# A change to a kernel

A Trainium2 kernel in Tile. Each change is traced through the code before it is run; then its result is given, and at the end why.

## The inputs

From the reference program:

~~~python
kernel_name = 'mk_sandwich_d1_jaxref_r4_2899e7'
_drawn_inputs = setup_inputs
def setup_inputs(seed: int=0):
    np.random.seed(seed)
    _w = jnp.asarray
    def _L0_attn_setup():
        import jax, jax.numpy as jnp
        import numpy as np
        B, S, DIM, HD = (64, 200, 256, 128)
        BASE = 10000.0
        def _rope(t, cos, sin):
            tr = t[..., 0::2]
            ti = t[..., 1::2]
            rr = tr * cos - ti * sin
            ri = tr * sin + ti * cos
            return jnp.stack([rr, ri], axis=-1).reshape(t.shape)
        key = jax.random.key(seed)
        ks = jax.random.split(key, 5)
        x = jax.random.normal(ks[0], (B, S, DIM), jnp.float32)
        si = DIM ** (-0.5)
        so = HD ** (-0.5)
        wq = jax.random.normal(ks[1], (HD, DIM), jnp.float32) * si
        wk = jax.random.normal(ks[2], (HD, DIM), jnp.float32) * si
        wv = jax.random.normal(ks[3], (HD, DIM), jnp.float32) * si
        wo = jax.random.normal(ks[4], (DIM, HD), jnp.float32) * so
        return {'x': x, 'wq': wq, 'wk': wk, 'wv': wv, 'wo': wo}
    _L0_attn_in = _L0_attn_setup()
    def _L0_ffn_setup():
        import jax, jax.numpy as jnp
        import numpy as np
        EPS = 1e-09
        RMS_EPS = 1e-06
        TOP_K = 2
        LOOPS = 2
        def _rmsnorm(x, w):
            var = jnp.mean(x * x, axis=-1, keepdims=True)
            return x * jax.lax.rsqrt(var + RMS_EPS) * w
        def _swiglu(x, w1, w3, w2):
            h = jax.nn.silu(x @ w1) * (x @ w3)
            return h @ w2
        key = jax.random.key(seed)
        ks = jax.random.split(key, 5)
        B, S, D, F, E = (4, 512, 256, 512, 8)
        z = jax.random.normal(ks[0], (B, S, D), dtype=jnp.float32)
        norm_w = jnp.ones((D,), dtype=jnp.float32)
        router_w = jax.random.normal(ks[1], (D, E), dtype=jnp.float32) * 0.02
        w1 = jax.random.normal(ks[2], (E, D, F), dtype=jnp.float32) * 0.02
        w3 = jax.random.normal(ks[3], (E, D, F), dtype=jnp.float32) * 0.02
        w2 = jax.random.normal(ks[4], (E, F, D), dtype=jnp.float32) * 0.02
        return {'z': z, 'norm_w': norm_w, 'router_w': router_w, 'w1': w1, 'w3': w3, 'w2': w2}
    _L0_ffn_in = _L0_ffn_setup()
    _d = {'L0_attn_x': _L0_attn_in['x'], 'L0_attn_wq': _L0_attn_in['wq'], 'L0_attn_wk': _L0_attn_in['wk'], 'L0_attn_wv': _L0_attn_in['wv'], 'L0_attn_wo': _L0_attn_in['wo'], 'L0_ffn_norm_w': _L0_ffn_in['norm_w'], 'L0_ffn_router_w': _L0_ffn_in['router_w'], 'L0_ffn_w1': _L0_ffn_in['w1'], 'L0_ffn_w3': _L0_ffn_in['w3'], 'L0_ffn_w2': _L0_ffn_in['w2']}
    _x0 = _d['L0_attn_x']
    _d['L0_attn_x'] = jax.random.normal(jax.random.fold_in(jax.random.key(seed), 1), (2, 2048, 256), dtype=_x0.dtype)
    del _x0
    return _d
def setup_inputs(seed=0):
    import zlib
    import numpy as np
    out = dict(_drawn_inputs(seed))
    spreads = {'L0_ffn_norm_w': (1.0, 0.6)}
    factors = {'L0_ffn_router_w': 4.253, 'L0_ffn_w1': 3.705, 'L0_ffn_w3': 3.655, 'L0_ffn_w2': 3.656}
    for name, (base, spread) in spreads.items():
        noise = np.random.default_rng([zlib.crc32(name.encode()), seed]).standard_normal(out[name].shape)
        drawn = base * np.exp(spread * noise) if base else spread * noise
        out[name] = jnp.asarray(drawn.astype(out[name].dtype))
    for name, factor in factors.items():
        out[name] = (out[name] * factor).astype(out[name].dtype)
    return out
~~~

## The kernel

This version passes the check below. Parts that the changes do not touch are left out, as marked.

~~~python
import math
from contextlib import ExitStack
import concourse.bass as bass
import concourse.tile as tile
from concourse import mybir
from concourse._compat import with_exitstack
from concourse.masks import make_identity
F32 = mybir.dt.float32
I32 = mybir.dt.int32
AF = mybir.ActivationFunctionType
ALU = mybir.AluOpType
AX = mybir.AxisListType
PSUM = bass.MemoryType.PSUM
DRAM = bass.MemoryType.DRAM
P = 128
G = 4
LN_EPS = 1e-5
RMS_EPS = 1e-6
TOPK_EPS = 1e-9
LOOPS = 2
TOP_K = 2
@with_exitstack
# ... lines 23 to 38 left out
):
    nc = tc.nc
    B, S, D = x.shape
    HD = wq.shape[0]
    E, _, F = w1.shape
    ND = D // P
    NF = F // P
    TB = G * P
    NT = S // P
    NBS = S // TB
    NB = B * NBS
    SCALE = 1.0 / math.sqrt(HD)
    NX = TOP_K * NT + E - 1
    WE = 2 * ND * F + NF * D
    R = D + E + 4
    C_W, C_ID = D, D + E
    xb = x.rearrange("b s d -> (b s) d").rearrange("(n t p) d -> n p t d", t=G, p=P)
    x2 = x.rearrange("b s d -> (b s) d").rearrange("(n t p) d -> n p t d", t=2, p=P)
    ob = out.rearrange("b s d -> (b s) d").rearrange("(n t p) d -> n p t d", t=2, p=P)
    left = dict(side="left")
    right = dict(side="right")
    const = ctx.enter_context(tc.tile_pool(name="const", bufs=1, **left))
    wpool = ctx.enter_context(tc.tile_pool(name="experts", bufs=1, **left))
    small = ctx.enter_context(tc.tile_pool(name="small", bufs=4, **left))
    dram = ctx.enter_context(tc.tile_pool(name="scratch", bufs=1, space=DRAM))
    att_ctx = ctx.enter_context(ExitStack())
    big = att_ctx.enter_context(tc.tile_pool(name="big", bufs=2, **right))
    x1d = [
        [dram.tile([P, 2, D], F32, name=f"x1d{b}_{i}", tag=f"x1d{b}_{i}") for i in range(NT // 2)]
        for b in range(B)
    ]
    zd = [dram.tile([S + P, D], F32, name=f"zd{b}", tag=f"zd{b}") for b in range(B)]
    def zrows(b, i):
        return zd[b][2 * i * P : 2 * (i + 1) * P, :].rearrange("(t p) d -> p t d", p=P)
    xs_d = [
        [dram.tile([NX * P, R], F32, name=f"xs{b}_{l}", tag=f"xs{b}_{l}") for l in range(LOOPS)]
        for b in range(B)
    ]
    ident = const.tile([P, P], F32, name="ident")
    make_identity(nc, ident)
    neg_half = const.tile([P, NT], F32, name="neg_half")
    nc.vector.memset(neg_half, -0.5)
    order = const.tile([P, E, NT], F32, name="order")
    for e in range(E):
        nc.vector.memset(order[:, e, :], float(E - e))
    ones = const.tile([P, P], F32, name="ones")
    nc.vector.memset(ones, 1.0)
    before = const.tile([P, P], F32, name="before")
    nc.gpsimd.affine_select(
        out=before,
        in_=ones,
        pattern=[[1, P]],
# ... lines 91 to 95 left out
    steps = const.tile([P, E, NT], F32, name="steps")
    for t in range(NT):
        nc.vector.memset(steps[:, :, t], float(t * P))
    tiles_i = const.tile([P, NX, E], F32, name="tiles_i")
    for i in range(NX):
        nc.vector.memset(tiles_i[:, i, :], float(i))
    token = const.tile([P, NT, 1], I32, name="token")
    nc.gpsimd.iota(token[:, :, 0], pattern=[[P, NT]], base=0, channel_multiplier=1)
    nw = const.tile([P, D], F32, name="nw")
    csum = const.tile([P, E], F32, name="csum")
    woT = const.tile([P, D + E], F32, name="woT")
    mvs = [const.tile([P, 3, NT, 2], F32, name=f"mvs{b}") for b in range(B)]
    rds = [const.tile([P, 3, NT], F32, name=f"rds{b}") for b in range(B)]
    yw = [const.tile([P, NT, E], F32, name=f"yw{b}") for b in range(B)]
    wr = const.tile([P, ND, E], F32, name="wr")
    p_v = ctx.enter_context(tc.tile_pool(name="values", bufs=2, **left))
    wall = wpool.tile([P, E, WE], F32, name="wall")
    def rsqrt(dst, src, eps):
        n = dst.shape[1]
        v = small.tile([P, G], F32, tag="rs_v", name="rs_v")
        nc.vector.tensor_scalar_add(v[:, :n], src, eps)
        nc.gpsimd.tensor_tensor(dst, v[:, :n], neg_half[:, :n], ALU.pow)
    def ln_stats(src, n, kept=None):
        st = small.tile([P, G, 6], F32, tag="ln_st", name="ln_st")
        if kept is None:
            mv = small.tile([P, G, 2], F32, tag="ln_mv", name="ln_mv")
            rstd = small.tile([P, G], F32, tag="ln_rstd", name="ln_rstd")
        else:
            b, k, t0 = kept
            mv = mvs[b][:, k, t0 : t0 + n, :]
            rstd = rds[b][:, k, t0 : t0 + n]
        for t in range(n):
            nc.vector.bn_stats(st[:, t, :], src[:, t, :])
            nc.vector.bn_aggr(mv[:, t, :], st[:, t, :])
        rsqrt(rstd[:, :n], mv[:, :n, 1], LN_EPS)
        return mv, rstd
    def ln_apply(dst, src, mv, rstd, t):
        nc.vector.tensor_scalar(
            dst, src, mv[:, t, 0:1], rstd[:, t : t + 1], ALU.subtract, ALU.mult
        )
    def load_expert(e):
        a = ND * F
        nc.sync.dma_start(
            out=wall[:, e, :a].rearrange("p (c f) -> p c f", c=ND),
            in_=w1[e].rearrange("(p c) f -> p c f", p=P),
        )
        nc.sync.dma_start(
            out=wall[:, e, a : 2 * a].rearrange("p (c f) -> p c f", c=ND),
            in_=w3[e].rearrange("(p c) f -> p c f", p=P),
        )
        nc.sync.dma_start(
            out=wall[:, e, 2 * a :].rearrange("p (c d) -> p c d", c=NF),
            in_=w2[e].rearrange("(p c) d -> p c d", p=P),
        )
    def load_blocks(dst, rows, i, n):
        w = D // 4
        for b in range(4):
            nc.sync.dma_start(
                out=dst[32 * b : 32 * (b + 1), :].rearrange("t (a d) -> t a d", d=w),
                in_=rows[i * P : (i + n) * P, b * w : (b + 1) * w].rearrange(
                    "(a t) d -> t a d", t=32
                ),
            )
    def turn_blocks(dst, src):
        n = dst.shape[1]
        nc.vector.transpose(
            out=dst.rearrange("p c (a t) -> p a c t", t=32),
            in_=src.rearrange("p (a d c) -> p a c d", a=4, c=n),
        )
    cleared = {}
    def after(i, j):
        info = mybir.DependencyInfo(mybir.DependencyClass.Sync, mybir.DependencyReason.DATA)
        tc.add_manual_dep(i.ins, j.ins.name, info, reason="rows by index")
    class Turn:
        def __init__(self, b, loop):
            self.b, self.loop = b, loop
            self.scattered = []
        def start(self, pool, tag, bufs):
            self.zn = pool.tile([P, NT, R], F32, tag=tag, name="zn", bufs=bufs)
            self.lg = rpool.tile([P, E, NT], F32, tag="lg", name="lg", bufs=2)
            self.rms = rpool.tile([P, NT], F32, tag="rms", name="rms", bufs=2)
            nc.vector.tensor_copy(
                self.zn[:, :, C_ID:].bitcast(I32), token.to_broadcast([P, NT, R - C_ID])
            )
        def load(self, i):
            z = rpool.tile([P, 2, D], F32, tag="z", name="z", bufs=3)
            nc.sync.dma_start(out=z, in_=zrows(self.b, i))
            return z
        def load_blocks(self, i):
            zb = fp.tile([P, 2, ND, P], F32, tag="zb", name="zb", bufs=2)
            load_blocks(zb.rearrange("p a c t -> p (a c t)"), zd[self.b], 2 * i, 2)
            return zb
        def first_logits(self):
            full = [P, NT, E]
            def col(a):
                return a.rearrange("p (t o) -> p t o", o=1).to_broadcast(full)
            mx, my, m1 = (mvs[self.b][:, k, :, 0] for k in range(3))
            rx, ry, r1 = (rds[self.b][:, k, :] for k in range(3))
            sd = rpool.tile([P, NT], F32, tag="fl_sd", name="fl_sd")
            sh = rpool.tile([P, NT], F32, tag="fl_sh", name="fl_sh")
            acc = rpool.tile(full, F32, tag="cum", name="fl_acc")
            tmp = rpool.tile(full, F32, tag="pos", name="fl_tmp")
            ms = rpool.tile([P, NT], F32, tag="fl_ms", name="fl_ms")
            nc.vector.tensor_mul(ms, mvs[self.b][:, 2, :, 1], r1)
            nc.vector.tensor_mul(ms, ms, r1)
            nc.vector.tensor_scalar_add(ms, ms, RMS_EPS)
            nc.gpsimd.tensor_tensor(self.rms, ms, neg_half, ALU.pow)
            nc.vector.scalar_tensor_tensor(
                sd, mvs[self.b][:, 0, :, 1], LN_EPS, rx, ALU.add, ALU.mult
            )
            yield
            nc.vector.tensor_mul(sh, my, ry)
            nc.vector.tensor_tensor(sh, mx, sh, ALU.subtract)
            nc.vector.tensor_tensor(sh, sh, m1, ALU.subtract)
            nc.vector.tensor_tensor(acc, vn[self.b][:, :, HD:], col(sd), ALU.mult)
            nc.vector.tensor_tensor(tmp, yw[self.b], col(ry), ALU.mult)
            yield
            nc.vector.tensor_add(acc, acc, tmp)
            nc.vector.tensor_tensor(
                tmp, csum.rearrange("p (o e) -> p o e", o=1).to_broadcast(full), col(sh), ALU.mult
            )
            nc.vector.tensor_add(acc, acc, tmp)
            nc.vector.tensor_mul(sd, r1, self.rms)
            nc.vector.tensor_tensor(self.lg.rearrange("p e t -> p t e"), acc, col(sd), ALU.mult)
            yield
        def logits(self, pool, tag):
            z, zb = self.load(0), self.load_blocks(0)
            yield
            raw = rpool.tile([P, NT, E], F32, tag="pos", name="raw")
            waiting = None
            for i in range(NT // 2):
                now = z, zb
                if i + 1 < NT // 2:
                    z, zb = self.load(i + 1), self.load_blocks(i + 1)
                sq = fp.tile([P, D], F32, tag="sq", name="sq", bufs=1)
                for t in range(2):
# ... lines 232 to 237 left out
                zT = fp.tile([P, 2, ND, P], F32, tag="zT", name="zT", bufs=2)
                for t in range(2):
                    turn_blocks(zT[:, t], now[1].rearrange("p a c t -> p a (c t)")[:, t])
                if waiting is not None:
                    nc.vector.tensor_copy(raw[:, 2 * i - 2 : 2 * i, :], waiting)
                yield
                pl = pool.tile([P, 2, E], F32, tag=tag, name="pl")
# ... lines 245 to 256 left out
            ms = rpool.tile([P, NT], F32, tag="fl_ms", name="ms")
# ... lines 258 to 266 left out
        def first_of_largest(self, s, tag):
            full = [P, E, NT]
            m = rpool.tile([P, 1, NT], F32, tag=f"{tag}_m", name=f"{tag}_m")
            oh = rpool.tile([P, E, NT], F32, tag=f"{tag}_oh", name=f"{tag}_oh")
            km = rpool.tile([P, 1, NT], F32, tag="km", name="km")
            nc.vector.tensor_reduce(m[:, 0, :], s.rearrange("p e t -> p t e"), AX.X, ALU.max)
            nc.vector.tensor_tensor(oh, s, m.to_broadcast(full), ALU.is_equal)
            nc.vector.tensor_mul(oh, oh, order)
            nc.vector.tensor_reduce(km[:, 0, :], oh.rearrange("p e t -> p t e"), AX.X, ALU.max)
            nc.vector.tensor_tensor(oh, oh, km.to_broadcast(full), ALU.is_equal)
            return m, oh
        def route(self, pool, tag):
            full = [P, E, NT]
            by_t = "p e t -> p t e"
            s = rpool.tile(full, F32, tag="sco", name="sco")
            m = rpool.tile([P, 1, NT], F32, tag="lgm", name="lgm")
# ... lines 283 to 290 left out
            m1, oh1 = self.first_of_largest(s, "t1")
            yield
            s2 = rpool.tile(full, F32, tag="sco2", name="sco2")
            nc.vector.scalar_tensor_tensor(s2, oh1, -2.0, s, ALU.mult, ALU.add)
            m2, oh2 = self.first_of_largest(s2, "t2")
            ch = rpool.tile(full, F32, tag="ch", name="ch")
            nc.vector.tensor_add(ch, oh1, oh2)
            yield
            chf = ch.rearrange("p e t -> p (e t)")
            pc = pool.tile([P, 2, E * NT], F32, tag=tag, name="pc")
            nc.tensor.matmul(pc[:, 0, :], lhsT=before, rhs=chf, start=True, stop=True)
            nc.tensor.matmul(pc[:, 1, :], lhsT=ones, rhs=chf, start=True, stop=True)
            den = rpool.tile([P, 1, NT], F32, tag="den", name="den")
            nc.vector.tensor_add(den, m1, m2)
            nc.vector.tensor_scalar_add(den, den, TOPK_EPS)
            nc.vector.reciprocal(den, den)
            cw = self.zn[:, :, C_W : C_W + E]
            nc.vector.tensor_tensor(s, s, ch, ALU.mult)
            nc.vector.tensor_tensor(
                cw, s.rearrange(by_t), den.rearrange("p o t -> p t o").to_broadcast([P, NT, E]), ALU.mult
            )
            yield
            yield
            cum = rpool.tile(full, F32, tag="cum", name="cum")
            nc.vector.tensor_tensor_scan(
                cum.rearrange("p e t -> p (e t)"), ones[:, : E * NT], pc[:, 1, :], 0.0, ALU.mult, ALU.add
            )
            pos = rpool.tile(full, F32, tag="pos", name="pos")
# ... lines 319 to 321 left out
            )
            nc.vector.tensor_tensor(posf, posf, pc[:, 0, :], ALU.add)
            yield
            first = rpool.tile([P, E], F32, tag="first", name="first")
            num = rpool.tile([P, E, 1], F32, tag="num", name="num")
            nc.vector.memset(first[:, 0:1], 0.0)
            nc.vector.tensor_copy(first[:, 1:], cum[:, : E - 1, NT - 1])
            nc.vector.tensor_tensor(num[:, :, 0], cum[:, :, NT - 1], first, ALU.subtract)
            more = rpool.tile(full, F32, tag="sco2", name="more")
            nc.vector.tensor_tensor(more, num.to_broadcast(full), steps, ALU.is_gt)
            nt = rpool.tile([P, E], F32, tag="nt", name="nt")
            nc.vector.tensor_reduce(nt, more, AX.X, ALU.add)
            yield
            end = rpool.tile([P, 1, E], F32, tag="end", name="end")
            nc.vector.tensor_tensor_scan(
                end[:, 0, :], ones[:, :E], nt, 0.0, ALU.mult, ALU.add
            )
            off = rpool.tile([P, E, 1], F32, tag="off", name="off")
# ... lines 340 to 346 left out
            for k, oh in enumerate((oh1, oh2)):
                nc.vector.tensor_mul(oh, oh, pos)
                pf = rpool.tile([P, NT], F32, tag="pf", name="pf")
                nc.vector.tensor_reduce(pf, oh.rearrange(by_t), AX.X, ALU.add)
                pi = rpool.tile([P, NT], I32, tag=f"row{k}", name=f"row{k}", bufs=2)
# ... lines 352 to 354 left out
            past = rpool.tile([P, NX, E + 1], F32, tag="past", name="past")
# ... lines 356 to 359 left out
            self.of = rpool.tile([P, NX, E], F32, tag="of", name="of", bufs=2)
            nc.vector.tensor_tensor(self.of, past[:, :, :E], past[:, :, 1:], ALU.subtract)
            yield
            ef = rpool.tile([P, NX], F32, tag="ef", name="ef")
            nc.vector.tensor_reduce(ef, past[:, :, 1:E], AX.X, ALU.add)
            self.expert = rpool.tile([P, NX], I32, tag="expert", name="expert", bufs=2)
            nc.vector.tensor_copy(self.expert, ef)
            yield
        def sort(self):
            ahead = [self.load(0), self.load(1)]
            yield
            for i in range(NT // 2):
                z = ahead.pop(0)
                if i + 2 < NT // 2:
                    ahead.append(self.load(i + 2))
                for t in (2 * i, 2 * i + 1):
                    nc.vector.scalar_tensor_tensor(
                        self.zn[:, t, :D],
                        z[:, t % 2, :],
                        self.rms[:, t : t + 1],
                        nw,
                        ALU.mult,
                        ALU.mult,
                    )
                    self.scatter(t)
                    yield
        def scatter(self, t):
            group = f"rows{self.b}_{self.loop}"
            for k in range(2):
                i = nc.gpsimd.indirect_dma_start(
                    out=xs_d[self.b][self.loop],
                    out_offset=bass.IndirectOffsetOnAxis(ap=self.rows[k][:, t : t + 1], axis=0),
                    in_=self.zn[:, t, :],
                    in_offset=None,
                )
                nc.gpsimd.memset(small.tile([1, 1], F32, tag="gap", name="gap"), 0.0)
                tc.declare_no_dep(i.ins, group=group, reason="rows of different pairs")
                tc.add_to_no_dep_group(group, i.ins)
                after(i, cleared[self.b, self.loop])
                self.scattered.append(i)
        def before(self, pool, tag, zn_pool, zn_tag):
            self.start(zn_pool, zn_tag, 2 if zn_tag == "big" else 1)
            if self.loop == 0:
                yield from self.first_logits()
            else:
                yield from self.logits(pool, tag)
            yield from self.route(pool, tag)
            yield from self.sort()
        def finish(self):
            ahead = []
            for i in range(NT // 2 + 2):
                if i < NT // 2:
                    z = self.load(i)
                    x1 = fp.tile([P, 2, D], F32, tag="x1", name="x1", bufs=2)
                    nc.sync.dma_start(out=x1, in_=x1d[self.b][i])
                    ahead.append((z, x1))
                if i >= 2:
                    z, x1 = ahead.pop(0)
                    mv, rstd = ln_stats(z, 2)
                    yield
                    for t in range(2):
                        ln_apply(z[:, t, :], z[:, t, :], mv, rstd, t)
                    nc.gpsimd.tensor_tensor(z, z, x1, ALU.add)
                    nc.sync.dma_start(out=ob[self.b * NT // 2 + i - 2], in_=z)
                yield
    turns = [[Turn(b, loop) for loop in range(LOOPS)] for b in range(B)]
    qkT = []
    vn = []
    with tc.tile_pool(name="proj1", bufs=1, **right) as p1, tc.tile_pool(
        name="proj", bufs=2, **right
    ) as pp, tc.tile_pool(name="proj_t", bufs=3, space=PSUM) as ps_t, tc.tile_pool(
        name="proj_m", bufs=4, space=PSUM
    ) as ps_m:
        wqkvT = p1.tile([P, ND, 3 * HD + E], F32, name="wqkvT")
        wn = []
        for i, w in enumerate((wq, wk, wv)):
            t = p1.tile([P, D], F32, tag=f"wn{i}", name=f"wn{i}")
            nc.scalar.dma_start(out=t, in_=w)
            wn.append(t)
        won = p1.tile([P, ND, HD], F32, name="won")
        nc.scalar.dma_start(out=won, in_=wo.rearrange("(c p) h -> p c h", p=P))
        xs = []
        def load_x(n):
            t = pp.tile([P, G, D], F32, tag="x", name="x", bufs=2)
            nc.sync.dma_start(out=t, in_=xb[n])
            xs.append(t)
        load_x(0)
        cs = p1.tile([P, NT, HD // 2], F32, name="cs")
        sn = p1.tile([P, NT, HD // 2], F32, name="sn")
# ... lines 449 to 451 left out
        nc.scalar.dma_start(
            out=nw, in_=norm_w.rearrange("(o d) -> o d", o=1).to_broadcast([P, D])
        )
        rwn = p1.tile([P, ND, E], F32, name="rwn")
        nc.scalar.dma_start(out=rwn, in_=router_w.rearrange("(c p) e -> p c e", p=P))
        nc.scalar.dma_start(out=wr, in_=router_w.rearrange("(p c) e -> p c e", c=ND))
        nwp = p1.tile([P, ND, 1], F32, name="nwp")
        nwc = p1.tile([P, ND, 1], F32, name="nwc")
        with nc.allow_non_contiguous_dma("norm_w by partitions"):
            nc.scalar.dma_start(out=nwc, in_=norm_w.rearrange("(c p o) -> p c o", p=P, o=1))
            nc.scalar.dma_start(out=nwp, in_=norm_w.rearrange("(p c o) -> p c o", c=ND, o=1))
        nc.vector.tensor_tensor(wr, wr, nwp.to_broadcast([P, ND, E]), ALU.mult)
        for c in range(ND):
            tp = ps_t.tile([P, 3, P], F32, tag="tp", name="tp_w")
            for i in range(3):
                nc.tensor.transpose(tp[:, i, :], wn[i][:, c * P : (c + 1) * P], ident)
            nc.vector.tensor_copy(wqkvT[:, c, : 3 * HD].rearrange("p (i h) -> p i h", i=3), tp)
            nc.vector.tensor_scalar_mul(wqkvT[:, c, 3 * HD :], rwn[:, c, :], nwc[:, c, :])
        tp = ps_t.tile([P, ND, P], F32, tag="tp", name="tp_wo")
        for c in range(ND):
            nc.tensor.transpose(tp[:, c, :], won[:, c, :], ident)
        nc.vector.tensor_copy(woT[:, :D].rearrange("p (c d) -> p c d", c=ND), tp)
        tp = ps_t.tile([P, 2, E], F32, tag="tp", name="tp_wr")
        for c in range(ND):
            nc.tensor.matmul(
                tp[:, 0, :],
                lhsT=won[:, c, :],
                rhs=wqkvT[:, c, 3 * HD :],
                start=(c == 0),
                stop=(c == ND - 1),
# ... lines 482 to 492 left out
        def project(n):
            b, g = divmod(n, NBS)
            if g == 0:
                qkT.append(big.tile([P, 2, S], F32, tag="big", name="qkT"))
                vn.append(p_v.tile([P, NT, HD + E], F32, tag="v", name="v"))
# ... lines 498 to 501 left out
            h = pp.tile([P, G, D], F32, tag="h", name="h", bufs=1)
            for t in range(G):
                ln_apply(h[:, t, :], xt[:, t, :], mv, rstd, t)
            hT = pp.tile([P, ND, TB], F32, tag="hT", name="hT")
            for c in range(ND):
                tp = ps_t.tile([P, G, P], F32, tag="tp", name="tp_h")
# ... lines 508 to 510 left out
            qk = pp.tile([P, G, 2, HD], F32, tag="qk", name="qk")
            for t in range(G):
                ti = g * G + t
                pm = ps_m.tile([P, 3 * HD + E], F32, tag="pm", name="pm")
# ... lines 515 to 523 left out
                tc_ = pp.tile([P, 2, HD // 2, 2], F32, tag="rc", name="rc")
                ts_ = pp.tile([P, 2, HD // 2, 2], F32, tag="rs", name="rs")
# ... lines 526 to 541 left out
        def transpose_qk(n, qk):
            b, g = divmod(n, NBS)
            for j in range(2):
                tp = ps_t.tile([P, G, P], F32, tag="tp", name="tp_qk")
                for t in range(G):
                    nc.tensor.transpose(tp[:, t, :], qk[:, t, j, :], ident)
                nc.any.tensor_copy(
                    qkT[b][:, j, g * TB : (g + 1) * TB].rearrange("p (t s) -> p t s", t=G), tp
                )
        waiting = None
        for n in range(NB):
            qk = project(n)
            if waiting is not None:
                transpose_qk(*waiting)
            waiting = (n, qk)
        transpose_qk(*waiting)
        zero = p1.tile([P, 1, R], F32, name="zero")
        nc.vector.memset(zero, 0.0)
        nc.gpsimd.iota(
            zero[:, :, C_ID].bitcast(I32), pattern=[[0, 1]], base=S, channel_multiplier=1
        )
        for b in range(B):
            nc.sync.dma_start(out=zd[b][S:, :], in_=zero[:, 0, :D])
            for l in range(LOOPS):
                cleared[b, l] = nc.sync.dma_start(
                    out=xs_d[b][l].rearrange("(i p) r -> p i r", p=P),
                    in_=zero.to_broadcast([P, NX, R]),
                )
        for e in range(E):
            load_expert(e)
    rpool = ctx.enter_context(tc.tile_pool(name="route", bufs=1, **left))
    KC = 512
    NKC = S // KC
    QG = 2
    with tc.tile_pool(name="prob", bufs=2 * QG * NKC - 4, **right) as pprob, tc.tile_pool(
        name="probT", bufs=3, **right
    ) as ppt, tc.tile_pool(name="att", bufs=1, **right) as pa, tc.tile_pool(
        name="att_s", bufs=NKC, space=PSUM
    ) as ps_s, tc.tile_pool(name="att_t", bufs=2, space=PSUM) as ps_t, tc.tile_pool(
        name="att_o", bufs=1, space=PSUM
    ) as ps_o:
        def scores(b, qi):
            m4 = small.tile([P, NKC], F32, tag="m4", name="m4")
            chunks = []
            for c in range(NKC):
                sc = ps_s.tile([P, KC], F32, tag="sc", name="sc")
                nc.tensor.matmul(
                    sc,
                    lhsT=qkT[b][:, 0, qi * P : (qi + 1) * P],
                    rhs=qkT[b][:, 1, c * KC : (c + 1) * KC],
                    start=True,
                    stop=True,
                )
                nc.vector.tensor_reduce(m4[:, c : c + 1], sc, AX.X, ALU.max)
                chunks.append(sc)
            nm = small.tile([P, 1], F32, tag="nm", name="nm")
            nc.vector.tensor_reduce(nm, m4, AX.X, ALU.max)
            nc.vector.tensor_scalar_mul(nm, nm, -SCALE)
            pr = []
            s4 = small.tile([P, NKC], F32, tag="s4", name="s4")
            for c in range(NKC):
                pc = pprob.tile([P, KC], F32, tag="pr", name="pr")
                nc.scalar.activation(
                    pc, chunks[c], AF.Exp, bias=nm, scale=SCALE, accum_out=s4[:, c : c + 1]
                )
                pr.append(pc)
            rs = small.tile([P, 1], F32, tag="rsum", name="rsum", bufs=8)
            nc.vector.tensor_reduce(rs, s4, AX.X, ALU.add)
            nc.vector.reciprocal(rs, rs)
            return pr, rs
        def values(b, prs, po, k0, k1):
            for kk in range(k0, k1, 2):
                tp = ps_t.tile([P, 2, QG, P], F32, tag="tp", name="tp_p")
# ... lines 615 to 618 left out
                pt = ppt.tile([P, 2, QG * P], F32, tag="pt", name="pt")
# ... lines 620 to 632 left out
        def attention_out(b, q0, prs, po):
            i2 = q0 // QG
            xr = pa.tile([P, QG, D], F32, tag="xr", name="xr")
            nc.sync.dma_start(out=xr, in_=x2[b * NT // 2 + i2])
            oT = pa.tile([P, QG * P], F32, tag="oT", name="oT")
            nc.scalar.copy(oT, po)
            y = pa.tile([P, QG, D + E], F32, tag="y", name="y")
            for i, (_, rs) in enumerate(prs):
                py = ps_o.tile([P, D + E], F32, tag="py" if i == 0 else "po", name="py")
# ... lines 642 to 656 left out
        tiles = [(b, q) for b in range(B) for q in range(NT)]
        ready = [scores(*tiles[i]) for i in range(QG)]
        first = turns[0][0].before(ps_o, "py", big, "big")
        for i in range(0, len(tiles), QG):
            b, q0 = tiles[i]
            prs, ready = ready, []
            po = ps_o.tile([P, QG * P], F32, tag="po", name="po")
            for j in range(QG):
                if i + QG + j < len(tiles):
                    ready.append(scores(*tiles[i + QG + j]))
                values(b, prs, po, j * NT // QG, (j + 1) * NT // QG)
                if b == 1:
                    for _ in range(3):
                        next(first, None)
            attention_out(b, q0, prs, po)
        assert next(first, None) is None
    att_ctx.close()
    fp = ctx.enter_context(tc.tile_pool(name="ffn", bufs=2, **right))
    ps_h = ctx.enter_context(tc.tile_pool(name="ffn_h", bufs=2, space=PSUM))
    ps_y = ctx.enter_context(tc.tile_pool(name="ffn_y", bufs=2, space=PSUM))
    ps_r = ctx.enter_context(tc.tile_pool(name="ffn_r", bufs=2, space=PSUM))
    A = ND * F
    AHEAD = 6
    LAG = 5
    class Job:
        def __init__(self, turn, i):
            self.turn, self.i = turn, i
        def load(self, other):
            n = 1 if other is None else 2
            rows = xs_d[self.turn.b][self.turn.loop]
            xb = fp.tile([P, 2, D], F32, tag="xb", name="xb", bufs=4)
            xw = fp.tile([P, 2, R - D], F32, tag="xw", name="xw", bufs=8)
            load_blocks(xb[:, :n, :].rearrange("p a d -> p (a d)"), rows, self.i, n)
            nc.sync.dma_start(
                out=xw[:, :n, :],
                in_=rows[self.i * P : (self.i + n) * P, D:].rearrange("(a p) d -> p a d", p=P),
            )
            for k, job in enumerate((self, other)[:n]):
                job.xb, job.xw = xb[:, k, :], xw[:, k, :]
        def turned(self):
            self.xT = fp.tile([P, ND, P], F32, tag="xT", name="xT", bufs=4)
            turn_blocks(self.xT, self.xb)
        def weights(self):
            self.w = small.tile([P, 1], F32, tag="w", name="w", bufs=4)
            pick = small.tile([P, E], F32, tag="pick", name="pick")
            nc.vector.tensor_tensor_reduce(
                out=pick,
                in0=self.xw[:, :E],
                in1=self.turn.of[:, self.i, :],
                op0=ALU.mult,
                op1=ALU.add,
                scale=1.0,
                scalar=0.0,
                accum_out=self.w,
            )
        def hidden(self):
            self.e = nc.tensor.value_load(
                self.turn.expert[0:1, self.i : self.i + 1], min_val=0, max_val=E - 1
            )
            p1 = ps_h.tile([P, F], F32, tag="p1", name="p1")
            p3 = ps_h.tile([P, F], F32, tag="p3", name="p3")
            for j, ps in enumerate((p1, p3)):
                for c in range(ND):
                    o = j * A + c * F
                    nc.tensor.matmul(
                        ps,
                        lhsT=self.xT[:, c, :],
                        rhs=wall[:, bass.ds(self.e, 1), o : o + F].rearrange("p o f -> p (o f)"),
                        start=(c == 0),
                        stop=(c == ND - 1),
                    )
            self.a = fp.tile([P, F], F32, tag="a", name="a")
            nc.scalar.activation(self.a, p1, AF.Silu)
            self.p3 = p3
        def gate(self):
            g = fp.tile([P, F], F32, tag="g", name="g", bufs=3)
            nc.vector.tensor_tensor(g, self.a, self.p3, ALU.mult)
            self.gd = dram.tile([P, F], F32, tag="gd", name="gd", bufs=4)
            nc.sync.dma_start(out=self.gd, in_=g)
        def hidden_back(self):
            self.gb = fp.tile([P, F], F32, tag="gb", name="gb", bufs=3)
            w = F // 4
            for b in range(4):
                nc.sync.dma_start(
                    out=self.gb[32 * b : 32 * (b + 1), :].rearrange("t (a d) -> t a d", d=w),
                    in_=self.gd[:, b * w : (b + 1) * w].rearrange("(a t) d -> t a d", t=32),
                )
        def turn_hidden(self):
            self.gT = fp.tile([P, NF, P], F32, tag="gT", name="gT", bufs=3)
            turn_blocks(self.gT, self.gb)
        def mix(self):
            py = ps_y.tile([P, D], F32, tag="y", name="py")
            for f in range(NF):
                o = 2 * A + f * D
                nc.tensor.matmul(
                    py,
                    lhsT=self.gT[:, f, :],
                    rhs=wall[:, bass.ds(self.e, 1), o : o + D].rearrange("p o d -> p (o d)"),
                    start=(f == 0),
                    stop=(f == NF - 1),
                )
            y = fp.tile([P, D], F32, tag="y", name="y", bufs=3)
            nc.scalar.mul(y, py, self.w)
            nc.gpsimd.indirect_dma_start(
                out=zd[self.turn.b],
                out_offset=bass.IndirectOffsetOnAxis(
                    ap=self.xw[:, E : E + 1].bitcast(I32), axis=0
                ),
                in_=y,
                in_offset=None,
                compute_op=ALU.add,
            )
    seq = [turns[b][loop] for loop in range(LOOPS) for b in range(B)]
    jobs = [Job(turn, i) for turn in seq for i in range(NX)]
    n = len(jobs)
    def load(m):
        if m < n and jobs[m].i % 2 == 0:
            jobs[m].load(jobs[m + 1] if jobs[m].i + 1 < NX else None)
    beside = iter(())
    with tc.manual_schedule():
        for m in range(AHEAD):
            load(m)
        for m in range(2):
            jobs[m].turned()
        for m in range(n + LAG):
            k, i = divmod(m, NX)
            if k < len(seq):
                if i == (0 if k == 0 else LAG + 2):
                    if k + 1 < len(seq):
                        beside = seq[k + 1].before(ps_r, "r", fp, "zn")
                    else:
                        beside = seq[k - 1].finish()
            if 0 <= m - 1 < n:
                jobs[m - 1].gate()
            if 0 <= m - LAG:
                jobs[m - LAG].weights()
                jobs[m - LAG].mix()
            next(beside, None)
            if 0 <= m - 2 < n:
                jobs[m - 2].hidden_back()
            if 0 <= m - 3 < n:
                jobs[m - 3].turn_hidden()
            load(m + AHEAD)
            if m + 2 < n:
                jobs[m + 2].turned()
            if m < n:
                jobs[m].hidden()
            next(beside, None)
            if i == NX - 1 and k < len(seq):
                for _ in beside:
                    pass
        for _ in seq[-1].finish():
            pass
def _rope_tables(seq, hd):
    import numpy as np
    inv_freq = np.float32(1.0) / np.float32(10000.0) ** (
        np.arange(0, hd, 2, dtype=np.float32) / np.float32(hd)
    )
    ang = np.zeros((seq, hd // 2), np.float32)
    ang[1:] = np.arange(seq - 1, dtype=np.float32)[:, None] * inv_freq[None, :]
    def by_tile(a):
        return np.ascontiguousarray(a.reshape(seq // P, P, hd // 2).transpose(1, 0, 2))
    return by_tile(np.cos(ang)), by_tile(np.sin(ang))
_INS = [
    "L0_attn_x",
# ... lines 822 to 831 left out
def kernel(**inputs):
# ... lines 833 to 837 left out
    _, seq, _ = inputs["L0_attn_x"].shape
    arrays["rope_cos"], arrays["rope_sin"] = _rope_tables(seq, inputs["L0_attn_wq"].shape[0])
    args = [
        nc.dram_tensor(name, a.shape, mybir.dt.from_np(a.dtype), kind="ExternalInput").ap()
        for name, a in arrays.items()
    ]
    args.append(
        nc.dram_tensor("out_0", inputs["L0_attn_x"].shape, F32, kind="ExternalOutput").ap()
# ... lines 846 to 851 left out
~~~

## The check

Each version is built for the chip and then run in the instruction-level simulator with its race detector on. The run must end, and the outputs must be finite and agree with the reference within bounds. A version can fail by a data race, a semaphore race, a deadlock, NaN or inf, wrong values, a read of memory that it has not written, or a refusal by the build. The simulator fills memory that was never written with NaN and refuses most reads of bytes that still belong to an earlier tile. Tile gives a tile its slot at its first write; tiles of one tag take their slots in the order in which the code first writes them, while other ready work may be reordered; a deadlock over slots is found when the kernel is built. The race detector takes semaphore waits and drains, with what follows from them, as order. Queue order serves between TensorE's matmuls and transposes, except in the row-tile case below; on another engine it does not order a compute instruction's write after an earlier compute instruction's read, whatever the distance. It also counts as data races, when nothing orders them, two engines on one PSUM bank and 32-partition quadrant, reads included; two matmuls from different row tiles of one tiling mode into one bank and quadrant; and two Pool instructions in which different Q7 cores both read or both write the same 16 partitions, the cores being counted from each operand's start partition. A wait on an engine's compute instruction covers its earlier compute instructions. Most reads of SBUF or PSUM bytes last written under another tensor's name are refused, padding included.

## Change 1, to the kernel above

~~~diff
--- before.py
+++ after.py
@@ -108,7 +108,8 @@
     rds = [const.tile([P, 3, NT], F32, name=f"rds{b}") for b in range(B)]
     yw = [const.tile([P, NT, E], F32, name=f"yw{b}") for b in range(B)]
     wr = const.tile([P, ND, E], F32, name="wr")
-    p_v = ctx.enter_context(tc.tile_pool(name="values", bufs=2, **left))
+    p_v = att_ctx.enter_context(tc.tile_pool(name="values", bufs=2, **right))
+    xw = [const.tile([P, NT, E], F32, name=f"xw{b}") for b in range(B)]
     wall = wpool.tile([P, E, WE], F32, name="wall")
     def rsqrt(dst, src, eps):
         n = dst.shape[1]
@@ -129,24 +130,28 @@
             nc.vector.bn_aggr(mv[:, t, :], st[:, t, :])
         rsqrt(rstd[:, :n], mv[:, :n, 1], LN_EPS)
         return mv, rstd
+    def ln_bias(mv, rstd, n):
+        nb = small.tile([P, G], F32, tag="ln_nb", name="ln_nb")
+        nc.vector.scalar_tensor_tensor(
+            nb[:, :n], mv[:, :n, 0], -1.0, rstd[:, :n], ALU.mult, ALU.mult
+        )
+        return nb
     def ln_apply(dst, src, mv, rstd, t):
         nc.vector.tensor_scalar(
             dst, src, mv[:, t, 0:1], rstd[:, t : t + 1], ALU.subtract, ALU.mult
         )
+    def spread(dst, src, n):
+        w = 32 * n
+        for b in range(4):
+            nc.sync.dma_start(
+                out=dst[32 * b : 32 * (b + 1)],
+                in_=src[w * b : w * (b + 1)].rearrange("(c q) f -> q c f", q=32),
+            )
     def load_expert(e):
         a = ND * F
-        nc.sync.dma_start(
-            out=wall[:, e, :a].rearrange("p (c f) -> p c f", c=ND),
-            in_=w1[e].rearrange("(p c) f -> p c f", p=P),
-        )
-        nc.sync.dma_start(
-            out=wall[:, e, a : 2 * a].rearrange("p (c f) -> p c f", c=ND),
-            in_=w3[e].rearrange("(p c) f -> p c f", p=P),
-        )
-        nc.sync.dma_start(
-            out=wall[:, e, 2 * a :].rearrange("p (c d) -> p c d", c=NF),
-            in_=w2[e].rearrange("(p c) d -> p c d", p=P),
-        )
+        spread(wall[:, e, :a].rearrange("p (c f) -> p c f", c=ND), w1[e], ND)
+        spread(wall[:, e, a : 2 * a].rearrange("p (c f) -> p c f", c=ND), w3[e], ND)
+        spread(wall[:, e, 2 * a :].rearrange("p (c d) -> p c d", c=NF), w2[e], NF)
     def load_blocks(dst, rows, i, n):
         w = D // 4
         for b in range(4):
@@ -160,7 +165,7 @@
         n = dst.shape[1]
         nc.vector.transpose(
             out=dst.rearrange("p c (a t) -> p a c t", t=32),
-            in_=src.rearrange("p (a d c) -> p a c d", a=4, c=n),
+            in_=src.rearrange("p (a c d) -> p a c d", a=4, c=n),
         )
     cleared = {}
     def after(i, j):
@@ -207,7 +212,7 @@
             nc.vector.tensor_mul(sh, my, ry)
             nc.vector.tensor_tensor(sh, mx, sh, ALU.subtract)
             nc.vector.tensor_tensor(sh, sh, m1, ALU.subtract)
-            nc.vector.tensor_tensor(acc, vn[self.b][:, :, HD:], col(sd), ALU.mult)
+            nc.vector.tensor_tensor(acc, xw[self.b], col(sd), ALU.mult)
             nc.vector.tensor_tensor(tmp, yw[self.b], col(ry), ALU.mult)
             yield
             nc.vector.tensor_add(acc, acc, tmp)
@@ -310,7 +315,6 @@
                 cw, s.rearrange(by_t), den.rearrange("p o t -> p t o").to_broadcast([P, NT, E]), ALU.mult
             )
             yield
-            yield
             cum = rpool.tile(full, F32, tag="cum", name="cum")
             nc.vector.tensor_tensor_scan(
                 cum.rearrange("p e t -> p (e t)"), ones[:, : E * NT], pc[:, 1, :], 0.0, ALU.mult, ALU.add
@@ -406,21 +410,34 @@
             yield from self.route(pool, tag)
             yield from self.sort()
         def finish(self):
-            ahead = []
-            for i in range(NT // 2 + 2):
+            work = {}
+            for i in range(NT // 2 + 5):
                 if i < NT // 2:
-                    z = self.load(i)
-                    x1 = fp.tile([P, 2, D], F32, tag="x1", name="x1", bufs=2)
+                    z = fp.tile([P, 2, D], F32, tag="zf", name="zf", bufs=4)
+                    nc.sync.dma_start(out=z, in_=zrows(self.b, i))
+                    x1 = fp.tile([P, 2, D], F32, tag="x1", name="x1", bufs=4)
                     nc.sync.dma_start(out=x1, in_=x1d[self.b][i])
-                    ahead.append((z, x1))
-                if i >= 2:
-                    z, x1 = ahead.pop(0)
-                    mv, rstd = ln_stats(z, 2)
-                    yield
+                    work[i] = z, x1
+                j = i - 4
+                if j >= 0 and j in work:
+                    z, x1, mv, rstd = work.pop(j)
+                    nc.vector.tensor_tensor(z, z, x1, ALU.add)
+                    nc.sync.dma_start(out=ob[self.b * NT // 2 + j], in_=z)
+                j = i - 3
+                if j in work:
+                    z, x1, mv, rstd = work[j]
+                    nb = ln_bias(mv, rstd, 2)
                     for t in range(2):
-                        ln_apply(z[:, t, :], z[:, t, :], mv, rstd, t)
-                    nc.gpsimd.tensor_tensor(z, z, x1, ALU.add)
-                    nc.sync.dma_start(out=ob[self.b * NT // 2 + i - 2], in_=z)
+                        nc.scalar.activation(
+                            z[:, t, :],
+                            z[:, t, :],
+                            AF.Identity,
+                            bias=nb[:, t : t + 1],
+                            scale=rstd[:, t : t + 1],
+                        )
+                j = i - 2
+                if j in work:
+                    work[j] = (*work[j], *ln_stats(work[j][0], 2))
                 yield
     turns = [[Turn(b, loop) for loop in range(LOOPS)] for b in range(B)]
     qkT = []
@@ -454,12 +471,12 @@
         )
         rwn = p1.tile([P, ND, E], F32, name="rwn")
         nc.scalar.dma_start(out=rwn, in_=router_w.rearrange("(c p) e -> p c e", p=P))
-        nc.scalar.dma_start(out=wr, in_=router_w.rearrange("(p c) e -> p c e", c=ND))
+        spread(wr, router_w, ND)
         nwp = p1.tile([P, ND, 1], F32, name="nwp")
         nwc = p1.tile([P, ND, 1], F32, name="nwc")
         with nc.allow_non_contiguous_dma("norm_w by partitions"):
             nc.scalar.dma_start(out=nwc, in_=norm_w.rearrange("(c p o) -> p c o", p=P, o=1))
-            nc.scalar.dma_start(out=nwp, in_=norm_w.rearrange("(p c o) -> p c o", c=ND, o=1))
+            spread(nwp, norm_w.rearrange("(d o) -> d o", o=1), ND)
         nc.vector.tensor_tensor(wr, wr, nwp.to_broadcast([P, ND, E]), ALU.mult)
         for c in range(ND):
             tp = ps_t.tile([P, 3, P], F32, tag="tp", name="tp_w")
@@ -573,13 +590,15 @@
     KC = 512
     NKC = S // KC
     QG = 2
-    with tc.tile_pool(name="prob", bufs=2 * QG * NKC - 4, **right) as pprob, tc.tile_pool(
+    with tc.tile_pool(name="prob", bufs=2 * QG * NKC - 5, **right) as pprob, tc.tile_pool(
         name="probT", bufs=3, **right
     ) as ppt, tc.tile_pool(name="att", bufs=1, **right) as pa, tc.tile_pool(
         name="att_s", bufs=NKC, space=PSUM
     ) as ps_s, tc.tile_pool(name="att_t", bufs=2, space=PSUM) as ps_t, tc.tile_pool(
         name="att_o", bufs=1, space=PSUM
     ) as ps_o:
+        for b in range(B):
+            nc.vector.tensor_copy(xw[b], vn[b][:, :, HD:])
         def scores(b, qi):
             m4 = small.tile([P, NKC], F32, tag="m4", name="m4")
             chunks = []
@@ -681,6 +700,7 @@
     class Job:
         def __init__(self, turn, i):
             self.turn, self.i = turn, i
+            self.first = self.second = None
         def load(self, other):
             n = 1 if other is None else 2
             rows = xs_d[self.turn.b][self.turn.loop]
@@ -731,16 +751,20 @@
         def gate(self):
             g = fp.tile([P, F], F32, tag="g", name="g", bufs=3)
             nc.vector.tensor_tensor(g, self.a, self.p3, ALU.mult)
-            self.gd = dram.tile([P, F], F32, tag="gd", name="gd", bufs=4)
-            nc.sync.dma_start(out=self.gd, in_=g)
+            if self.second is None:
+                gd = self.first.gd
+            else:
+                gd = self.gd = dram.tile([2 * P, F], F32, tag="gd", name="gd", bufs=4)
+            nc.sync.dma_start(out=gd[:P] if self.second is not None else gd[P:], in_=g)
         def hidden_back(self):
-            self.gb = fp.tile([P, F], F32, tag="gb", name="gb", bufs=3)
+            gb = fp.tile([P, 2, F], F32, tag="gb", name="gb", bufs=2)
             w = F // 4
             for b in range(4):
                 nc.sync.dma_start(
-                    out=self.gb[32 * b : 32 * (b + 1), :].rearrange("t (a d) -> t a d", d=w),
+                    out=gb[32 * b : 32 * (b + 1)].rearrange("t k (a d) -> t (k a) d", d=w),
                     in_=self.gd[:, b * w : (b + 1) * w].rearrange("(a t) d -> t a d", t=32),
                 )
+            self.gb, self.second.gb = gb[:, 0, :], gb[:, 1, :]
         def turn_hidden(self):
             self.gT = fp.tile([P, NF, P], F32, tag="gT", name="gT", bufs=3)
             turn_blocks(self.gT, self.gb)
@@ -755,8 +779,10 @@
                     start=(f == 0),
                     stop=(f == NF - 1),
                 )
+            self.py = py
+        def add(self):
             y = fp.tile([P, D], F32, tag="y", name="y", bufs=3)
-            nc.scalar.mul(y, py, self.w)
+            nc.scalar.mul(y, self.py, self.w)
             nc.gpsimd.indirect_dma_start(
                 out=zd[self.turn.b],
                 out_offset=bass.IndirectOffsetOnAxis(
@@ -769,44 +795,50 @@
     seq = [turns[b][loop] for loop in range(LOOPS) for b in range(B)]
     jobs = [Job(turn, i) for turn in seq for i in range(NX)]
     n = len(jobs)
+    for m in range(0, n, 2):
+        jobs[m].second, jobs[m + 1].first = jobs[m + 1], jobs[m]
     def load(m):
         if m < n and jobs[m].i % 2 == 0:
             jobs[m].load(jobs[m + 1] if jobs[m].i + 1 < NX else None)
+    def slot(m, beside):
+        if 0 <= m - 1 < n:
+            jobs[m - 1].gate()
+        if 0 <= m - LAG - 1:
+            jobs[m - LAG - 1].add()
+        next(beside, None)
+        if 0 <= m - 3 < n and (m - 3) % 2 == 0:
+            jobs[m - 3].hidden_back()
+        if 0 <= m - 4 < n:
+            jobs[m - 4].turn_hidden()
+        load(m + AHEAD)
+        if m + 2 < n:
+            jobs[m + 2].turned()
+        if m < n:
+            jobs[m].hidden()
+        if 0 <= m - LAG < n:
+            jobs[m - LAG].weights()
+            jobs[m - LAG].mix()
+        next(beside, None)
+    ctx.enter_context(tc.manual_schedule())
     beside = iter(())
-    with tc.manual_schedule():
-        for m in range(AHEAD):
-            load(m)
-        for m in range(2):
-            jobs[m].turned()
-        for m in range(n + LAG):
-            k, i = divmod(m, NX)
-            if k < len(seq):
-                if i == (0 if k == 0 else LAG + 2):
-                    if k + 1 < len(seq):
-                        beside = seq[k + 1].before(ps_r, "r", fp, "zn")
-                    else:
-                        beside = seq[k - 1].finish()
-            if 0 <= m - 1 < n:
-                jobs[m - 1].gate()
-            if 0 <= m - LAG:
-                jobs[m - LAG].weights()
-                jobs[m - LAG].mix()
-            next(beside, None)
-            if 0 <= m - 2 < n:
-                jobs[m - 2].hidden_back()
-            if 0 <= m - 3 < n:
-                jobs[m - 3].turn_hidden()
-            load(m + AHEAD)
-            if m + 2 < n:
-                jobs[m + 2].turned()
-            if m < n:
-                jobs[m].hidden()
-            next(beside, None)
-            if i == NX - 1 and k < len(seq):
-                for _ in beside:
-                    pass
-        for _ in seq[-1].finish():
-            pass
+    for m in range(AHEAD):
+        load(m)
+    for m in range(2):
+        jobs[m].turned()
+    for m in range(n + LAG + 1):
+        k, i = divmod(m, NX)
+        if k < len(seq):
+            if i == (0 if k == 0 else LAG + 3):
+                if k + 1 < len(seq):
+                    beside = seq[k + 1].before(ps_r, "r", fp, "zn")
+                else:
+                    beside = seq[k - 1].finish()
+        slot(m, beside)
+        if i == NX - 1 and k < len(seq):
+            for _ in beside:
+                pass
+    for _ in seq[-1].finish():
+        pass
 def _rope_tables(seq, hd):
     import numpy as np
     inv_freq = np.float32(1.0) / np.float32(10000.0) ** (
~~~

### Trace

**Step 1. The hunks, in order.**
- `p_v` moves from `ctx`/left to `att_ctx`/right. New const tiles `xw[b]` are [128,16,8].
- `ln_bias` is new (tag `ln_nb`). `spread` is new, and `load_expert` uses it.
- `turn_blocks` reads its source as `(a c d)` instead of `(a d c)`.
- `first_logits` reads `xw[self.b]` in place of `vn`. `route` loses one `yield`.
- `finish` is rewritten: tag `zf` bufs 4, `x1` bufs 2 to 4, three stages behind the loads, ScalarE Identity, add on VectorE.
- `wr` and `nwp` are loaded through `spread`.
- `prob` goes from 12 to 11 bufs. `xw[b]` is copied from `vn`.
- Jobs are paired by `first`/`second`. `gd` becomes [256,512], and `gb` becomes [128,2,512] with 2 bufs.
- `mix` splits into `mix` and `add`. `slot` is new, and `manual_schedule` is entered on `ctx`.

**Step 2. Does the new feature order agree everywhere?** Constants: ND=2, NF=4, NT=16, NX=39, n=156.
- `load_blocks` puts feature 64b+d' on partition group b. `(a c d)` makes d'=32c+d, so feature 64b+32c+d reaches partition 32b+d, chunk c.
- `spread` gives `dst[32b+q, c] = src[64b+32c+q]` for n=2, which is the same map.
- For the hidden side, w=128 and c runs to 4: feature 128b+32c+d on both sides.
- `wr` and `nwp` use n=2, the map of `zT`. The old pattern 2p+c is gone from every operand fed by `turn_blocks`.
- `wqkvT` uses `rwn` and `nwc`, untouched. The values agree.

**Step 3. `xw` and `vn`.** The first read of `xw[b]` is in `first_logits`. The writer is `nc.vector.tensor_copy(xw[b], vn[b][:, :, HD:])`, placed before `scores`, hence before any call of `first`. The old code read the same `vn` columns. `Job.load` has a local `xw`, which does not shadow the list in `first_logits`. Turn 1 reads `xw` after `att_ctx.close()`, when `vn` is gone, so the copy carries it.

**Step 4. Space.** In the projection phase growth is 1024 for `xw` plus about 128 for `ln_nb`. Printed tiles in bytes:
- wall 98304, big 2×17152 (`zn` is the larger tile of that tag), values 17408, const about 9312, small about 1920;
- proj1 about 16624, proj about 32768.

The sum is about 210640 against about 212,800; unseen lines could add tiles, which cannot be judged. Attention loses 2048 and gains 1152. The FFN phase gains 8192+4096+2048+1152 and frees 17408. No overflow follows from printed lines.

**Step 5. `prob` with 11 slots.** Held: 8 chunks of `prs`. The first `scores` inside the loop wants 4 more, so the twelfth exp waits for a chunk of `prs`. That chunk is freed by `values(…, 0, 8)`, later in code but dependent only on older chunks, `tp`, `pt` and `po`. This region is outside `manual_schedule`, and ready work may go ahead of the blocked exp. Part of `values` is left out; on the printed lines there is no cycle.

**Step 6. Paired jobs.**
- Job 0: `hidden` in slot 0, `gate` in slot 1 writes `gd[:P]`.
- Job 1: `gate` in slot 2 writes `gd[P:]`.
- `hidden_back(0)` in slot 3 reads all 256 rows; `turn_hidden` runs in slots 4 and 5; `mix` in 5 and 6; `add` in 6 and 7.
- Middle: 38 pairs with 39 across turns. The gates are in slots 39 and 40, and the read is in 41.
- Last: job 155 gates in 156, `add` in 161 = n+5, the last m of the range.

`gb` pairs come every two slots; a pair is done two slots after its load, so two bufs suffice. `py` of job j is read in slot j+6 before `mix(j+1)` writes another. For `xw`, jobs s−5 to s+6 are alive at a load, at most 7 or so pairs of 8. For `xb`, the odd turn boundary reaches 4 of 4.

**Step 7. Are loads of the next turn still after its scatters?** The first load of turn k+1 is in slot i=33. `before` now starts at i=8, which leaves 51 calls of `next`, against 53 before, and one yield fewer is needed. The exact yield count is partly left out; about 47 is implied by the printed structure. Adds of turn k end at i=5 of the following turn, before the start at 8. No fault is shown.

**Step 8. `finish`, slots run by hand.** Each trip i first writes
`z = fp.tile(… tag="zf" … bufs=4)` and `nc.sync.dma_start(out=z, in_=zrows(self.b, i))`.
Only afterwards comes `j = i - 4`, the VectorE add and `nc.sync.dma_start(out=ob[…+ j], in_=z)`.
- i=0 to 3: z0, z1, z2, z3 take all four slots.
- i=4: the load of z4 needs a slot, but z0's last reader, the store to `ob`, comes later in the same trip. Five tiles are wanted where four exist.

Does the old `finish` show this is harmless? Its `x1` had 2 bufs and three wanted at i=2. But `x1_0` was released by a Pool add, on another queue, needing nothing later from the sync queue. Its `z` had 3 bufs and the store of z0 preceded the load of z3. The new `zf` differs: blocked load and releasing store are both on `nc.sync`.

If `manual_schedule` keeps each engine in code order, the load of z4 stands in front of the store of z0 and neither can go. If the store, once ready, may be moved ahead, the trip resolves. Which holds is left open here. `x1` at bufs 4 has the same excess, but is freed by VectorE, which does not sit behind the load.

**Step 9. The rest of `finish`.** Bias −mean·rstd with scale rstd gives (x−mean)·rstd, which the Trainium skill's ScalarE page allows: `func(scale * in + bias)` with [128,1] operands. `ln_nb`, `ln_mv` and `ln_rstd` have 4 bufs and live one or two trips. `work` tuples have two entries until the stats and four after, matching the unpackings. `j = 8` at i=12 is not in `work`.

**Step 10. Weighing.** Feature order, pairing, `xw` and the ScalarE form close on printed lines. Space and the yield count close only as far as printed lines go. What remains is `zf`: four slots for five tiles, with the release behind the request on the same sync queue inside `manual_schedule`. It is met at the fifth trip of the first `finish`, whatever the data. The forecast is a deadlock over slots found at the build, with real doubt because a reordered store would dissolve it.

Verdict before the run: it deadlocks (chance of passing: 41 in 100).

### Result

The version deadlocked.

~~~text
DeadlockException: Deadlock detected!
Tile zf_10673 (needed by I-10674, InstDMACopy from kernel.py::417) is waiting for a slot of tag 'zf' (without tag= or offset=, a tile's tag is its name) of pool 'ffn' (bufs=4); all of that tag's slots are held by zf_10546, zf_10591, zf_10603, zf_10646.
If the tiles on a line above must be live at the same time, raise bufs= for their tag or give some of them another tag.
  line 879, in kernel: with tile.TileContext(nc) as tc:
~~~

## Trying a fix

Step 8 found this: zf_10673, requested by I-10674, is z4, and zf_10546, zf_10591, zf_10603 and zf_10646 are z0 to z3. The `j = i - 4` add and store must precede both loads, which also cures the excess on `x1` and needs no fifth buffer.

~~~diff
--- before.py
+++ after.py
@@ -413,4 +413,9 @@
             work = {}
             for i in range(NT // 2 + 5):
+                j = i - 4
+                if j >= 0 and j in work:
+                    z, x1, mv, rstd = work.pop(j)
+                    nc.vector.tensor_tensor(z, z, x1, ALU.add)
+                    nc.sync.dma_start(out=ob[self.b * NT // 2 + j], in_=z)
                 if i < NT // 2:
                     z = fp.tile([P, 2, D], F32, tag="zf", name="zf", bufs=4)
@@ -419,9 +424,4 @@
                     nc.sync.dma_start(out=x1, in_=x1d[self.b][i])
                     work[i] = z, x1
-                j = i - 4
-                if j >= 0 and j in work:
-                    z, x1, mv, rstd = work.pop(j)
-                    nc.vector.tensor_tensor(z, z, x1, ALU.add)
-                    nc.sync.dma_start(out=ob[self.b * NT // 2 + j], in_=z)
                 j = i - 3
                 if j in work:
~~~

At i=4 the add frees x1_0 and the store frees z0 before z4 and x1_4 are requested, so four slots serve four live tiles in every trip, and the last trips only drain `work`. No space is added. The later stages keep their order and tuple shapes. The other rings, counted at the job slots, fit. The remaining risk is a fault the deadlock hid: the yields in lines left out. A pass is likely. Chance of passing: 85 in 100.

The patched version passed the check.

The run confirms that writing the add and store before the loads cures the deadlock; the patched version was not run on a chip. "must precede" is too strong, since five buffers would also free the load. "four live tiles in every trip" is the maximum, and "only drain" is false: trip 9 still takes `ln_stats` and trip 10 the Identity. Given up is a load of tile i ahead of the store of tile i−4.

## Why change 1 failed

The rule: where a load and the store that frees its slot share a queue in code order, the store must be written first, unless the tag has slots for all the tiles live at the load or some of them get another tag. The message gives the held slots. The two runs show that the code order of the load and the store counts under `tc.manual_schedule()`: the patched version differs only in where the add and the store stand, and it passed. That the order is kept for each queue, and not over all engines, fits the old `finish`, where the Pool add that freed `x1_0` was written after the load that needed its slot, and that version passed. The old `finish` was protected by its lag of two trips: with three `z` slots, each store preceded the load that reused its slot.

On a chip. The build stops while the instructions are being ordered, so no program exists and nothing reaches a chip.

The trace in hindsight. The forecast was right, by the right cause. Step 8 decided it, and its open doubt, whether a ready store may move ahead of the blocked load, is settled: it did not. Steps 4, 5 and 7 rested partly on left-out lines; the patched version, which keeps those lines, settles space, the 11 `prob` slots and the turn boundary for this check only.

One range is a job short, though its count holds. Step 6 says "at most 7 or so pairs of 8" for jobs s−5 to s+6: `load(m + AHEAD)` in slot s fills jobs s+6 and s+7, and `add` of job s−6 is written before it, so the jobs still needed at a load of a pair are s−5 to s+7. These 13 jobs lie in 7 tiles, so the count of 7 of 8 stands.

To carry over. When a software pipeline under `tc.manual_schedule()` loads at the top of a trip and retires tile i−4 by a store on the same queue lower in the same trip, count the tiles live at the load: a lag of 4 needs five slots unless the retiring store is written before the load on that queue.
